# A change to a kernel

A Trainium2 kernel in raw Bass. Each change is traced through the code before it is run; then its result is given, and at the end why.

## The inputs

The reference program's inputs, by name, type and shape:

~~~text
x: float32 [16, 100, 256]
ctx_768: float32 [16, 361, 192]
L0_attn_w_qkvff: float32 [1280, 256]
L0_attn_w_gated: float32 [256, 256]
L0_attn_b_gated: float32 [256]
L0_attn_w_proj: float32 [256, 256]
L0_attn_b_proj: float32 [256]
L0_attn_gn_w: float32 [256]
L0_attn_gn_b: float32 [256]
L0_attn_w_ff: float32 [256, 512]
L0_attn_rms_w: float32 [256]
L0_xattn_Wq: float32 [256, 256]
L0_xattn_bq: float32 [256]
L0_xattn_Wk: float32 [192, 256]
L0_xattn_bk: float32 [256]
L0_xattn_Wv: float32 [192, 256]
L0_xattn_bv: float32 [256]
L0_xattn_Wo: float32 [256, 256]
L0_xattn_bo: float32 [256]
L0_ffn_Wg: float32 [8, 256]
L0_ffn_W1: float32 [8, 512, 256]
L0_ffn_W2: float32 [8, 512, 256]
L0_ffn_W3: float32 [8, 256, 512]
L1_attn_W_in: float32 [256, 4256]
L1_attn_conv_w: float32 [2176, 1, 4]
L1_attn_conv_b: float32 [2176]
L1_attn_A_log: float32 [32]
L1_attn_D_param: float32 [32]
L1_attn_dt_bias: float32 [32]
L1_attn_norm_w: float32 [2048]
L1_attn_W_out: float32 [2048, 256]
L1_xattn_Wq: float32 [256, 1024]
L1_xattn_Wk: float32 [192, 1024]
L1_xattn_Wv: float32 [192, 1024]
L1_xattn_Wo: float32 [1024, 256]
L1_xattn_bo: float32 [256]
L1_ffn_rhs: float32 [256, 256]
~~~

## The kernel

This version passes the check below. Parts that the changes do not touch are left out, as marked.

~~~python
import numpy as np
import concourse.bass as bass
from concourse import mybir
from contextlib import ExitStack
NB, T, C = 16, 100, 256
NT = NB * T
KV, CK = 361, 192
KO = (0, 120, 240)
KC = 121
EPS = 1e-5
def constants():
    f = np.float32
# ... lines 13 to 24 left out
    scale = (sv[None, :].astype(np.float64) ** power[:, None].astype(np.float64)).astype(f)
# ... lines 26 to 30 left out
    for sc in (scale, (f(1) / scale).astype(f)):
# ... lines 32 to 42 left out
        self.eng, self.sem, self.n = eng, sem, 0
    def did(self, ins):
        ins.then_inc(self.sem, 1)
        self.n += 1
        self.eng.wait_ge(self.sem, self.n)
class Banks:
# ... lines 49 to 51 left out
        self.at = {}
    def place(self, k, name):
        self.used[k] += 1
        self.at[name] = (k, self.used[k])
        return self.tensors[k]
    def of(self, name):
        return self.tensors[self.at[name][0]]
# ... lines 59 to 61 left out
    def filled(self, name):
        k, n = self.at[name]
        return self.full[k], n
    def read(self, name):
        k, n = self.at[name]
        return self.empty[k], n
    def sets(self, name):
        return self.full[self.at[name][0]], 1
    def frees(self, name):
        return self.empty[self.at[name][0]], 1
def build(nc, A, out):
    f32, bf16, f16, i32 = mybir.dt.float32, mybir.dt.bfloat16, mybir.dt.float16, mybir.dt.int32
    ACT, ALU, AX = mybir.ActivationFunctionType, mybir.AluOpType, mybir.AxisListType
    MAXALL = bass.bass_isa.ReduceOp.max
    with ExitStack() as ctx:
        def sem(n):
            return ctx.enter_context(nc.semaphore(n))
# ... lines 79 to 84 left out
        def at(reg, name, shape, dt=f32):
            size = int(np.prod(shape[1:])) * (2 if dt in (bf16, f16) else 4)
            o = pos[reg]
            pos[reg] = o + (size + 31) // 32 * 32
            assert pos[reg] <= limit[reg], (reg, name, pos[reg])
            return nc.alloc_sbuf_tensor_at(name, list(shape), dt, offset=base + o)
        def several(reg, name, n, shape, dt=f32):
            return [at(reg, f"{name}{i}", shape, dt) for i in range(n)]
        psum = ctx.enter_context(nc.psum_tensor("psum", [128, 8, 512], f32))
        B = Banks([psum[:, i, :] for i in range(8)],
                  [sem(f"full{i}") for i in range(8)], [sem(f"empty{i}") for i in range(8)])
# ... lines 96 to 114 left out
        ident = at("p", "ident_s", [128, 128])
# ... lines 116 to 227 left out
        def retention_pe(pe):
            ra = [0, 0]
            def put(name, ring=0):
                ra[ring] += 1
                ps = B.place((0, 2)[ring] + ra[ring] % 2, name)
                need(pe, B.before(name))
                return ps
# ... lines 235 to 326 left out
        def retention_dve(v, vs):
# ... lines 328 to 377 left out
                v.tensor_tensor(hd1(y_[:, 0, :]), hd1(py[0:T, 0:256]), bch(m_[:, 1, :]), ALU.subtract).then_inc(*B.frees(("py", b)))
# ... lines 379 to 397 left out
            def query_scale():
                v.wait_ge(s_w2, 64)
                v.tensor_reduce(scq[:, 0, :], wq2[:, :, :].rearrange("p k n -> p (k n)").unsqueeze(1), AX.X, ALU.max,
                                apply_absolute_value=True).then_inc(s_qmax, 1)
# ... lines 402 to 553 left out
        def expert_scale(v, vs, e):
            sc = wsc[e % 2]
# ... lines 556 to 605 left out
        def cross16_pe(pe):
            pj = [0]
            def put(name):
                pj[0] += 1
                ps = B.place(2 + pj[0] % 2, name)
                need(pe, B.before(name))
                return ps
# ... lines 613 to 683 left out
        def cross16_dve(v, vs):
# ... lines 685 to 701 left out
            for i in range(NB * 16 + 13):
# ... lines 703 to 734 left out
                r_ = rb[b % 3]
# ... lines 736 to 745 left out
                if i == 12:
                    v.wait_ge(s_g3, 32)
                    v.tensor_reduce(gsc[:, 0, :], wg3[:, :, :].rearrange("p k n -> p (k n)").unsqueeze(1), AX.X, ALU.max,
                                    apply_absolute_value=True).then_inc(s_gmax, 1)
# ... lines 750 to 764 left out
        def cross16_act(s, own):
# ... lines 766 to 772 left out
            for i in range(NB * 16 + 13):
# ... lines 774 to 785 left out
                if 0 <= j < NB * 16 and j % 4 != 3:
# ... lines 787 to 789 left out
                    s.activation(PT0[j % 4][:, :, :], B.of(("pt0", j))[0:KC, 0:3 * T].rearrange("p (j t) -> p j t", j=3), ACT.Copy).then_inc(*B.frees(("pt0", j)))
# ... lines 791 to 793 left out
                if i == 18:
                    s.wait_ge(s_gup, 1)
                    s.activation(wg3s[:, 0, :, :], wg3[:, :, :], ACT.Copy, scale=gsc[:, 5, :]).then_inc(s_ghi, 1)
# ... lines 797 to 800 left out
        def cross16_pool(g, own):
            def ready(b):
# ... lines 803 to 810 left out
                g.tensor_tensor(qb0[b % 2][:, :, :, :], QT0[b // 2 % 2][:, :, o:o + T].unsqueeze(2).to_broadcast([128, 2, 8, T]),
                                hmask[:, :].unsqueeze(1).unsqueeze(3).to_broadcast([128, 2, 8, T]), ALU.mult).then_inc(s_qb0, 1)
# ... lines 813 to 816 left out
                g.tensor_tensor(xb0[b % 2][:, :], x[:, b, :], bor0[:, :], ALU.add).then_inc(s_xb0, 1)
            ready(0)
            for i in range(NB * 16 + 13):
# ... lines 820 to 825 left out
                if i == 12:
                    g.wait_ge(s_gmax, 1)
                    g.partition_all_reduce(gsc[:, 1, :], gsc[:, 0, :], 128, MAXALL).then_inc(s_gall, 1)
# ... lines 829 to 849 left out
        s_w4, s_w4b, s_one = sem("ld_w4"), sem("ld_wout"), sem("ones_set")
        s_win = [sem("ld_win0"), sem("ld_win1")]
        s_gd, s_ge, s_hhi, s_hlo, s_wt = sem("gate_gap"), sem("gate_exp"), sem("h_hi"), sem("h_split"), sem("wt_ready")
        s_nmax, s_nall, s_nscale, s_nhi, s_nlo = (sem(n) for n in ("win_max", "win_maxall", "win_scale", "win_hi", "win_split"))
# ... lines 854 to 863 left out
        def moe_pe(pe):
# ... lines 865 to 871 left out
            last.then_inc(*B.sets("gate"))
            warm(pe, 40)
            for u in range(UNITS + 1):
                for q in range(4):
                    if u < UNITS:
# ... lines 877 to 881 left out
                        for n in range(2):
# ... lines 883 to 889 left out
                            mm(pe, ps[:, 0:400], pairs).then_inc(*B.sets(name))
                    if u > 0:
# ... lines 892 to 902 left out
                        mm(pe, ps[0:T, 0:256], pairs).then_inc(*B.sets(name))
# ... lines 904 to 913 left out
        def moe_dve(v, vs):
# ... lines 915 to 927 left out
            v.tensor_tensor(gm[:, 4, :], gm[:, 2, :], gm[:, 0, :], ALU.subtract).then_inc(s_gd, 1)
# ... lines 929 to 938 left out
            def window(p, q):
                i = p % 2
                r_ = wraw[i]
                sc = nsc[:, :, 4 * p:4 * p + len(win_parts(p))]
                if q == 1:
                    v.wait_ge(s_win[i], 16 * (p // 2 + 1))
                    if p < 8:
                        v.tensor_reduce(sc[:, 0, :], r_[:, :, :].rearrange("p k (n c) -> p n k c", n=4), AX.XY, ALU.max,
                                        apply_absolute_value=True).then_inc(s_nmax, 1)
                    else:
                        vs.did(v.tensor_reduce(sc[:, 0, 0:1], r_[:, :, 0:128].unsqueeze(1), AX.XY, ALU.max, apply_absolute_value=True))
                        v.tensor_reduce(sc[:, 0, 1:2], r_[:, :, 128:160].unsqueeze(1), AX.XY, ALU.max, apply_absolute_value=True).then_inc(s_nmax, 1)
                if q == 2:
                    v.wait_ge(s_nall, p + 1)
                    power(v, vs, sc)
                    v.tensor_scalar(sc[:, 2, 0:1], sc[:, 6, 0:1], 1.0, None, ALU.mult).then_inc(s_nscale, 1)
                if q >= 2:
                    for m, o, w in win_parts(p)[2 * (q - 2):2 * (q - 2) + 2]:
                        c = slice(512 * p + o, 512 * p + o + w)
                        v.wait_ge(s_nhi, m + 1)
                        v.scalar_tensor_tensor(win[:, 1, :, c], r_[:, :, o:o + w], nsc[:, 5, m:m + 1], win[:, 0, :, c], ALU.mult, ALU.subtract).then_inc(s_nlo, 1)
            weigh(0)
            for u in range(UNITS + 1):
                for q in range(4):
                    if u < UNITS:
                        e = u // 4
                        sc = wsc[e % 2]
# ... lines 966 to 970 left out
                        v.scalar_tensor_tensor(h32[j % 3][:, :], B.of(("up2", u, q))[:, 0:400], sc[:, 7, 0:1], sil[j % 3][:, :], ALU.mult, ALU.mult).then_inc(*B.frees(("up2", u, q)))
                        v.wait_ge(s_hhi, j + 1)
                        v.tensor_tensor(hT[u % 2][:, 1, q, :], h32[j % 3][:, :], hT[u % 2][:, 0, q, :], ALU.subtract).then_inc(s_hlo, 1)
                    if u > 0:
# ... lines 975 to 980 left out
                        v.scalar_tensor_tensor(acc[:, b, :], B.of(("dn", u - 1, q))[0:T, 0:256], wt[e % 2][:, b:b + 1], src[:, b, :],
                                               ALU.mult, ALU.add).then_inc(*B.frees(("dn", u - 1, q)))
# ... lines 983 to 1008 left out
        def moe_act(s, own):
            s.wait_ge(s_gd, 1)
            s.activation(gm[:, 5, :], gm[:, 4, :], ACT.Exp).then_inc(s_ge, 1)
            for u in range(UNITS + 1):
                for q in range(4):
                    if u < UNITS:
# ... lines 1015 to 1020 left out
                        s.activation(sil[j % 3][:, :], B.of(("up1", u, q))[:, 0:400], ACT.Silu, scale=wsc[e % 2][:, 6, 0:1]).then_inc(*B.frees(("up1", u, q)))
# ... lines 1022 to 1024 left out
                        s.activation(hT[u % 2][:, 0, q, :], h32[j % 3][:, :], ACT.Copy).then_inc(s_hhi, 1)
                    if u > 0:
# ... lines 1027 to 1034 left out
                        if u <= 9:
# ... lines 1036 to 1041 left out
                            if q >= 2:
                                for m, o, w in win_parts(p)[2 * (q - 2):2 * (q - 2) + 2]:
                                    s.wait_ge(s_nscale, p + 1)
                                    s.activation(win[:, 0, :, 512 * p + o:512 * p + o + w], wraw[i][:, :, o:o + w], ACT.Copy, scale=nsc[:, 5, m:m + 1]).then_inc(s_nhi, 1)
# ... lines 1046 to 1048 left out
        def moe_pool(g, own):
            g.memset(ones[:, :], 1.0).then_inc(s_one, 1)
            for u in range(UNITS + 1):
                for q in range(4):
                    if u > 0:
# ... lines 1054 to 1059 left out
                        if u <= 9 and q == 1:
                            sc = nsc[:, :, 4 * (u - 1):4 * (u - 1) + len(win_parts(u - 1))]
                            g.wait_ge(s_nmax, u)
                            g.partition_all_reduce(sc[:, 1, :], sc[:, 0, :], 128, MAXALL).then_inc(s_nall, 1)
# ... lines 1064 to 1090 left out
        s_w5 = [sem(f"ld_w5{m}") for m in range(4)]
        s_pad, s_wo, s_dt, s_dact, s_conv, s_xc, s_ct = (sem(n) for n in (
            "pad_set", "wout_scaled", "dt_step", "dt_act", "conv_done", "xc_ready", "cT_ready"))
        s_avg, s_avv, s_Mv, s_Mg, s_yz, s_sqd, s_sum, s_oc, s_rvar, s_rinv = (sem(n) for n in (
            "spread_pool", "spread_dve", "m_dve", "m_pool", "y_gated4", "y_squared", "y_summed", "out_added", "rms_var", "rms_inv"))
        s_5max, s_5all, s_5sc = sem("w5_max"), sem("w5_maxall"), sem("w5_scale")
# ... lines 1097 to 1115 left out
        def spread(eng, b, p, sig):
# ... lines 1117 to 1120 left out
            eng.tensor_tensor(spread_tile(b, p)[:, :, :], aa[:, b, 8 * p:8 * p + 8].unsqueeze(2).to_broadcast([T, 8, T]),
                              tri[:, 1, :].unsqueeze(1).to_broadcast([T, 8, T]), ALU.mult).then_inc(sig, 1)
        def mamba_pe(pe):
            rg = {"in": 0, "seg": 0, "tr": 0}
            def put(ring, first, name):
                rg[ring] += 1
                ps = B.place(first + rg[ring] % 2, name)
                need(pe, B.before(name))
                return ps
            def inproj(u, k):
# ... lines 1131 to 1137 left out
                mm(pe, ps[:, 0:200], [p for n in range(2) for p in xpair(n, tok, win[:, 0, n, col:col + 128], win[:, 1, n, col:col + 128])]).then_inc(*B.sets(("in", u, c)))
# ... lines 1139 to 1148 left out
            last.then_inc(*B.sets("dt"))
# ... lines 1150 to 1152 left out
            for u in range(8):
# ... lines 1154 to 1156 left out
                for n in range(8):
                    p, q = n // 2, n % 2
                    for b in (2 * u, 2 * u + 1):
                        ts = slice((b % 2) * T, (b % 2) * T + T)
                        if n == 0:
                            ps = put("tr", 4, ("G", b))
                            pe.matmul(ps[0:T, 0:T], xc[0:64, 16, ts], cT[u % 2][:, ts], start=True, stop=True).then_inc(*B.sets(("G", b)))
# ... lines 1164 to 1168 left out
                        pe.matmul(ps[0:T, 0:400], tri[:, 0, :], spread_tile(b, p)[:, 4 * q:4 * q + 4, :], start=True, stop=True).then_inc(*B.sets(("seg", b, p, q)))
                        if q == 0:
                            ps = put("tr", 4, ("xd", b, p))
                            for c in range(4):
                                last = pe.transpose(ps[0:T, c * 128:c * 128 + 128], xc[:, 4 * p + c, ts], ident[:, :])
                            last.then_inc(*B.sets(("xd", b, p)))
# ... lines 1175 to 1181 left out
                for c in range(19):
                    if u < 7 and c + 4 < 17:
                        inproj(u + 1, c + 4)
                    if c < 16:
                        cs = slice(c * 128, c * 128 + 128)
                        tok = slice(u * 200, u * 200 + 200)
                        ps = put("seg", 2, ("z", u, c))
                        mm(pe, ps[:, 0:200], [p for n in range(2) for p in xpair(n, tok, win[:, 0, n, cs], win[:, 1, n, cs])]).then_inc(*B.sets(("z", u, c)))
                    if 0 <= c - 1 < 16:
                        d = c - 1
                        ps = put("tr", 4, ("y", u, d))
# ... lines 1193 to 1201 left out
                        last.then_inc(*B.sets(("y", u, d)))
# ... lines 1203 to 1212 left out
                for bb in range(2):
                    pe.matmul(B.of(("po4", 2 * u + bb))[0:T, 256:257], sumr[u % 2][:, bb * T:bb * T + T], ones[:, :],
                              start=False, stop=True, skip_group_check=True).then_inc(*B.sets(("po4", 2 * u + bb)))
# ... lines 1216 to 1218 left out
        def mamba_dve(v, vs):
# ... lines 1220 to 1227 left out
            def conv(u, k):
# ... lines 1229 to 1231 left out
                vs.did(v.scalar_tensor_tensor(b2(cv_[:, 1, :]), xp_[:, :, 0:100], cw[:, c, 0:1], b2(cv_[:, 0, :]), ALU.mult, ALU.add))
                vs.did(v.scalar_tensor_tensor(b2(cv_[:, 0, :]), xp_[:, :, 1:101], cw[:, c, 1:2], b2(cv_[:, 1, :]), ALU.mult, ALU.add))
                v.scalar_tensor_tensor(b2(xc[:, c, :]), xp_[:, :, 2:102], cw[:, c, 2:3], b2(cv_[:, 0, :]), ALU.mult, ALU.add).then_inc(s_conv, 1)
# ... lines 1235 to 1239 left out
            def times_g(b, n):
# ... lines 1241 to 1244 left out
                v.tensor_tensor(Mb[b % 2][:, h0:h0 + 4, :], Mb[b % 2][:, h0:h0 + 4, :], Gm[b % 2][:, :].unsqueeze(1).to_broadcast([T, 4, T]), ALU.mult).then_inc(s_Mv, 1)
            def close4(b):
                r_ = rb[b % 3]
                v.wait_ge(s_rinv, b + 1)
                v.scalar_tensor_tensor(r_[:, :], B.of(("po4", b))[0:T, 0:256], rs[b % 4][:, 1:2], x[:, b, :], ALU.mult, ALU.add).then_inc(*B.frees(("po4", b)))
                v.wait_ge(*B.read(("po4", b)))
                ln_stats(v, vs, 3 * NB + b, r_[:, :])
# ... lines 1252 to 1254 left out
            v.scalar_tensor_tensor(r0.rearrange("p (b h) -> p b h", h=32), B.of("dt")[0:T, 0:512].rearrange("p (b h) -> p b h", h=32),
                                   nsc[0:T, 6, 33:34], hb(hrow[:, 1, :]), ALU.mult, ALU.add).then_inc(*B.frees("dt"))
            v.wait_ge(s_dact, 3)
            v.tensor_scalar(arow[:, 1, :], arow[:, 0, :], -1.0, None, ALU.mult)
            v.tensor_scalar(w0, r1, 1.0, None, ALU.add).then_inc(s_dt, 1)
            v.wait_ge(s_dt, 1)
            vs.did(v.tensor_scalar(w1, w0, -1.0, 1e-30, ALU.add, ALU.add))
            v.wait_ge(s_dact, 4)
            vs.did(v.reciprocal(w0, w1))
            vs.did(v.scalar_tensor_tensor(w1, r2, 1e-30, w0, ALU.add, ALU.mult))
            vs.did(v.tensor_tensor(w0, w1, r1, ALU.mult))
            vs.did(v.scalar_tensor_tensor(dtb[:, :, :].rearrange("p b h -> p (b h)"), r0, 0.0, w0, ALU.max, ALU.add))
# ... lines 1267 to 1271 left out
            for u in range(8):
                if u:
                    v.wait_ge(*B.filled(("y", u - 1, 15)))
                for n in range(8):
                    p, q = n // 2, n % 2
                    for b in (2 * u, 2 * u + 1):
# ... lines 1278 to 1288 left out
                        if q == 0:
                            v.wait_ge(*B.filled(("xd", b, p)))
                            v.tensor_tensor(xd[b % 2][:, 512 * p:512 * p + 512].rearrange("p (h d) -> p h d", d=64),
                                            B.of(("xd", b, p))[0:T, :].rearrange("p (h d) -> p h d", d=64),
                                            dtb[:, b, 8 * p:8 * p + 8].unsqueeze(2).to_broadcast([T, 8, 64]), ALU.mult).then_inc(*B.frees(("xd", b, p)))
# ... lines 1294 to 1306 left out
                for c in range(19):
                    if u < 7 and 1 <= c and c + 3 < 17:
                        conv(u + 1, c + 3)
                    if 0 <= c - 1 < 16:
# ... lines 1311 to 1316 left out
                        v.scalar_tensor_tensor(y_[:, :], xcT[u % 2][:, d, :], dcol[:, 0, d:d + 1], B.of(("y", u, d))[:, 0:200], ALU.mult, ALU.add).then_inc(*B.frees(("y", u, d)))
# ... lines 1318 to 1320 left out
                    if u == 7 and 8 <= c < 12:
                        m = c - 8
                        v.wait_ge(s_w5[m], 16)
                        v.tensor_reduce(sc5[:, 0, m:m + 1], raw5[:, m:m + 1, :], AX.X, ALU.max, apply_absolute_value=True).then_inc(s_5max, 1)
# ... lines 1325 to 1327 left out
                for bb in range(2):
                    b = 2 * u + bb
                    v.wait_ge(*B.filled(("po4", b)))
                    v.tensor_scalar(rs[b % 4][:, 0:1], B.of(("po4", b))[0:T, 256:257], 1.0 / 2048, EPS, ALU.mult, ALU.add).then_inc(s_rvar, 1)
# ... lines 1332 to 1339 left out
        def mamba_act(s, own):
# ... lines 1341 to 1344 left out
            s.activation(r1, r1, ACT.Exp, scale=-1.0).then_inc(s_dact, 1)
# ... lines 1346 to 1349 left out
            def conv_in(u, k):
# ... lines 1351 to 1355 left out
                s.activation(xp[j % 3][:, :, 3:103], ps[:, 0:200].rearrange("p (b t) -> p b t", b=2), ACT.Copy, scale=nsc[:, 6, 16 + c:17 + c])
                s.activation(cv[j % 3][:, 0, :], ps[:, 0:200], ACT.Identity, bias=cw[:, c, 4:5], scale=cw3[:, c:c + 1]).then_inc(*B.frees(("in", u, c)))
# ... lines 1358 to 1373 left out
            for u in range(8):
# ... lines 1375 to 1388 left out
                for c in range(19):
# ... lines 1390 to 1395 left out
                    if c < 16:
# ... lines 1397 to 1399 left out
                        s.activation(zr[c % 4][:, :], B.of(("z", u, c))[:, 0:200], ACT.Silu, scale=nsc[:, 6, c:c + 1]).then_inc(*B.frees(("z", u, c)))
# ... lines 1401 to 1409 left out
        def mamba_pool(g, own):
            for i in range(3):
                g.memset(xp[i][:, :, 0:3], 0.0).then_inc(s_pad, 1)
            for u in range(8):
                for n in range(8):
                    for b in (2 * u, 2 * u + 1):
                        if n % 4 == 1:
# ... lines 1417 to 1419 left out
                            g.tensor_tensor(Mb[b % 2][:, h0:h0 + 4, :], Mb[b % 2][:, h0:h0 + 4, :], Gm[b % 2][:, :].unsqueeze(1).to_broadcast([T, 4, T]), ALU.mult).then_inc(s_Mg, 1)
# ... lines 1421 to 1427 left out
                for d in range(16):
# ... lines 1429 to 1434 left out
                    else:
                        g.wait_ge(s_sum, 16 * u + d)
                        g.tensor_tensor(sm[:, :], sm[:, :], sqr[d % 4][:, :], ALU.add).then_inc(s_sum, 1)
                    if u == 7 and d == 11:
                        g.wait_ge(s_5max, 4)
                        g.partition_all_reduce(sc5[:, 1, :], sc5[:, 0, :], 128, MAXALL).then_inc(s_5all, 1)
# ... lines 1441 to 1451 left out
        wo5 = at("w", "wo5", [128, 2, 8, C], f16)
        MAGIC = 12582912.0
        region("5", R0, whole)
        w5c = at("5", "w5c", [128, 4])
# ... lines 1456 to 1466 left out
        qxb = several("5", "qxb", 2, [T, C], bf16)
        qxT = several("5", "qxT", 2, [128, 2, T], bf16)
        rq = several("5", "rq", 2, [T, C])
# ... lines 1470 to 1476 stand in the diff
        P1 = several("5", "P1_", 4, [T, 2, KV])
        PT1 = several("5", "PT1_", 4, [KC, 3, T])
        st1 = several("5", "st1_", 2, [T, 3, 16])
        assert pos["5"] <= whole - 33024
        OT1 = several("5", "OT1_", 2, [128, 2, 8, T], f16)
        xb1 = several("5", "xb1_", 2, [T, C])
        bor1 = at("5", "bor1", [T, C])
        s_ctx1, s_out = [sem("ld_ctx1_0"), sem("ld_ctx1_1")], [sem(f"st_out{i}") for i in range(4)]
# ... lines 1485 to 1492 stand in the diff
            if b > 1:
                sp.wait_ge(s_c5lo, b - 1)
            sp.dma_start(ctx1[b % 2][:, :, :], A["ctxD"][b]).then_inc(s_ctx1[b % 2], 16)
# ... lines 1496 to 1513 left out
        PAIRS = NB * 8
# ... lines 1515 to 1523 left out
        def cross64_pe(pe):
            pj = [0]
            def put(name):
                pj[0] += 1
                ps = B.place(4 + pj[0] % 2, name)
                need(pe, B.before(name))
                return ps
# ... lines 1531 to 1535 left out
            def piece(b, kind, c):
                ps = put((kind, b, c))
                s_ = cts[b % 2]
# ... lines 1539 to 1546 left out
                if kind == "k":
                    if c == 0:
                        pe.wait_ge(s_c5lo, b + 1)
                    last = mm(pe, ps[:, 0:KV], products(wk5, slice(c * 128, c * 128 + 128), s_, slice(0, KV), False))
                if kind == "v":
# ... lines 1552 to 1557 stand in the diff
                if p == 0:
                    pe.wait_ge(*B.read(("q", b - b % 2, 3)))
                    pe.wait_ge(*B.read(("k", b, 7)))
                for m in range(2):
# ... lines 1562 to 1564 left out
                    pe.matmul(ps[0:T, 0:KV], QT1[b // 2 % 2][hs, p, ts], KT1[b % 2][hs, p, :], start=True, stop=True).then_inc(*B.sets(name))
            def turn(j, m):
# ... lines 1567 to 1571 left out
                for n in range(3):
                    last = pe.transpose(ps[0:KC, n * T:n * T + T], P1[j % 4][:, m, KO[n]:KO[n] + KC], ident[0:T, 0:T])
                last.then_inc(*B.sets(("pt5", h)))
            def values(j):
# ... lines 1576 to 1590 left out
                last.then_inc(*(B.sets(name) if p % 4 == 3 else (s_av5, 1)))
            pe.wait_ge(s_qwb, 2)
            pe.wait_ge(s_idb, 1)
            for k in range(2):
                ps = put(("rw", k))
                for n in range(2):
                    last = pe.transpose(ps[:, 0:128].bitcast(bf16)[:, n * 128:n * 128 + 128], qwb[:, n, k * 128:k * 128 + 128], idb[:, :])
                last.then_inc(*B.sets(("rw", k)))
            ps = put("srow")
            pe.wait_ge(s_scb, 1)
# ... lines 1601 to 1610 stand in the diff
                    scores(i)
                for kind, c in parts[:cut]:
                    piece(b1, kind, c)
                if 0 <= i - 2 < PAIRS:
# ... lines 1615 to 1617 left out
                if 0 <= i - 3 < PAIRS:
                    values(i - 3)
                if 0 <= i - 2 < PAIRS:
                    turn(i - 2, 1)
                b, r = divmod(i - 11, 8)
                if 0 <= b < NB:
                    if r == 0:
                        ps = put(("wo5", b))
                        pe.wait_ge(*B.read(("av5", b, 0)))
                        pe.wait_ge(*B.read(("av5", b, 1)))
                        pairs = [p for k in range(8) for p in three(OT1[b % 2][:, 0, k, :], OT1[b % 2][:, 1, k, :], wo5[:, 0, k, :], wo5[:, 1, k, :])]
                        mm(pe, ps[0:T, 0:256], pairs).then_inc(*B.sets(("wo5", b)))
                    if r == 3:
                        ps = put(("qt", b))
# ... lines 1632 to 1634 left out
                        last.then_inc(*B.sets(("qt", b)))
                    if r == 4:
                        ps = put(("pq", b))
# ... lines 1638 to 1640 left out
                        mm(pe, ps[0:T, 0:256], [(qxT[b % 2][:, k, :], wb[:, k, :]) for k in range(2)]).then_inc(*B.sets(("pq", b)))
# ... lines 1642 to 1649 left out
        def scores2(i):
            k = 2 * (i % 2)
            return psum[0:T, k:k + 2, 0:KV]
        def cross64_dve(v, vs):
            def low(w, m):
                up = sc5[:, 5, m:m + 1]
                v.scalar_tensor_tensor(w[:, 1, :], raw5[:, m, 0:1024], up, w[:, 0, :], ALU.mult, ALU.subtract).then_inc(s_w5lo, 1)
# ... lines 1657 to 1674 stand in the diff
                        v.wait_ge(*B.filled(("sc5", 16 * b - 33)))
                    v.wait_ge(*B.filled((kind, b, c)))
                    v.tensor_copy(QT1[b // 2 % 2][:, 2 * c:2 * c + 2, :], B.of((kind, b, c))[:, 0:400].rearrange("p (m t) -> p m t", m=2)).then_inc(*B.frees((kind, b, c)))
            v.wait_ge(s_w5hi, 1)
            low(wk5, 0)
            v.wait_ge(s_w5hi, 2)
            v.scalar_tensor_tensor(wq5[:, 1, :, :].rearrange("p k n -> p (k n)"), raw5[:, 2, :], sc5[:, 5, 2:3], wq5[:, 0, :, :].rearrange("p k n -> p (k n)"), ALU.mult, ALU.subtract).then_inc(s_w5lo, 1)
# ... lines 1682 to 1684 left out
            v.scalar_tensor_tensor(wo5[:, 1, :, :].rearrange("p k n -> p (k n)"), raw5[:, 3, :], sc5[:, 5, 3:4], wo5[:, 0, :, :].rearrange("p k n -> p (k n)"), ALU.mult, ALU.subtract).then_inc(s_w5lo, 1)
            vs.did(v.tensor_tensor(w5c[:, 2:3], sc5[:, 3, 2:3], sc5[:, 3, 0:1], ALU.mult))
            v.tensor_scalar(w5c[:, 0:1], w5c[:, 2:3], 2.0 ** -33, None, ALU.mult)
            vs.did(v.tensor_tensor(w5c[:, 3:4], sc5[:, 3, 1:2], sc5[:, 3, 3:4], ALU.mult))
            v.tensor_scalar(w5c[:, 1:2], w5c[:, 3:4], 2.0 ** -15, None, ALU.mult).then_inc(s_w5c, 1)
            v.tensor_copy(idb[:, :], ident[:, :]).then_inc(s_idb, 1)
            v.wait_ge(s_rhs, 16)
            vs.did(v.tensor_reduce(rm[:, 0, :], rT[:, :, :], AX.X, ALU.max, apply_absolute_value=True))
            vs.did(v.tensor_scalar(rm[:, 1, :], rm[:, 0, :], 1e-12, 1.0 / 127.0, ALU.max, ALU.mult))
            vs.did(v.reciprocal(rm[:, 2, :], rm[:, 1, :]))
            v.tensor_copy(scb[:, :, 0:T], rm[:, 1, :].unsqueeze(2).to_broadcast([128, 2, T])).then_inc(s_scb, 1)
            for k in range(2):
                vs.did(v.tensor_scalar(qw[:, k, :], rT[:, k, :], rm[:, 2, k:k + 1], MAGIC, ALU.mult, ALU.add))
                vs.did(v.tensor_scalar(qw[:, k, :], qw[:, k, :], MAGIC, 127.0, ALU.subtract, ALU.min))
                v.tensor_scalar(qwb[:, k, :], qw[:, k, :], -127.0, None, ALU.max).then_inc(s_qwb, 1)
            for k in range(2):
                v.wait_ge(*B.filled(("rw", k)))
                v.tensor_copy(wb[:, k, :], B.of(("rw", k))[:, 0:128].bitcast(bf16)).then_inc(*B.frees(("rw", k)))
            v.wait_ge(*B.filled("srow"))
# ... lines 1704 to 1710 stand in the diff
            for i in range(PAIRS + 9):
                if i < PAIRS:
                    b, p = divmod(i, 8)
                    v.wait_ge(*B.filled(("sc5", 2 * i)))
                    v.wait_ge(*B.filled(("sc5", 2 * i + 1)))
                    v.tensor_reduce(st1[b % 2][:, 0, 2 * p:2 * p + 2], scores2(i), AX.X, ALU.max, negate=True).then_inc(s_max5, 1)
                if 0 <= i - 1 < PAIRS:
                    b, p = divmod(i - 1, 8)
# ... lines 1719 to 1734 stand in the diff
                    v.tensor_tensor(OT1[b % 2][:, 1, 4 * n:4 * n + 4, :], B.of(("av5", b, n))[:, 0:400].rearrange("p (c t) -> p c t", c=4),
                                    OT1[b % 2][:, 0, 4 * n:4 * n + 4, :], ALU.subtract).then_inc(*B.frees(("av5", b, n)))
                if 0 <= i - 2 < PAIRS:
                    d, s_ = turned5(v, 2 * (i - 2) + 1)
                    v.tensor_copy(d, s_).then_inc(*B.frees(("pt5", 2 * (i - 2) + 1)))
                b, r = divmod(i - 11, 8)
                if not 0 <= b < NB:
                    continue
# ... lines 1743 to 1751 stand in the diff
                    vs.did(ln_norm(v, 64 + 2 * b, r_[:, :], x[:, b, :]))
                    vs.did(v.tensor_reduce(sc6[:, 0, b:b + 1], x[:, b, :], AX.X, ALU.max, apply_absolute_value=True))
                    vs.did(v.tensor_scalar(sc6[:, 1, b:b + 1], sc6[:, 0, b:b + 1], 1e-12, 1.0 / 127.0, ALU.max, ALU.mult))
                    vs.did(v.reciprocal(sc6[:, 2, b:b + 1], sc6[:, 1, b:b + 1]))
                if r == 2:
                    vs.did(v.tensor_scalar(q_[:, :], x[:, b, :], sc6[:, 2, b:b + 1], 127.0, ALU.mult, ALU.min))
                    vs.did(v.tensor_scalar(q_[:, :], q_[:, :], -127.0, MAGIC, ALU.max, ALU.add))
                    if b > 1:
                        v.wait_ge(*B.filled(("qt", b - 2)))
                    v.tensor_scalar(qxb[b % 2][:, :], q_[:, :], MAGIC, None, ALU.subtract).then_inc(s_quant, 1)
                if r == 4:
# ... lines 1763 to 1765 left out
                    vs.did(v.tensor_tensor(rq[b % 2][:, :], rq[b % 2][:, :], x[:, b, :], ALU.add))
# ... lines 1767 to 1770 left out
                    ln_norm(v, 65 + 2 * b, rq[b % 2][:, :], ob[b % 4][:, :]).then_inc(s_ob, 1)
        def cross64_act(s, own):
            def k1024(m):
                return raw5[:, m, :].rearrange("p (k n) -> p k n", k=2)
# ... lines 1775 to 1790 stand in the diff
                        s.wait_ge(s_zc, 2)
                    if c == 0 and b > 1:
                        s.wait_ge(*B.filled(("av5", b - 2, 1)))
                    s.wait_ge(*B.filled((kind, b, c)))
                    s.activation(VV1[b % 2][:, j, 512 * n:512 * n + 512], B.of((kind, b, c))[0:KC, 0:512], ACT.Copy, scale=zcol[0:KC, z:z + 1]).then_inc(*B.frees((kind, b, c)))
            s.activation(wk5[:, 0:3:2, :], k1024(0), ACT.Copy, scale=sc5[:, 5, 0:1]).then_inc(s_w5hi, 1)
            s.activation(wq5[:, 0, :, :], k1024(2), ACT.Copy, scale=sc5[:, 5, 2:3]).then_inc(s_w5hi, 1)
            s.activation(wv5[:, 0:3:2, :], k1024(1), ACT.Copy, scale=sc5[:, 5, 1:2]).then_inc(s_w5hi, 1)
            s.activation(wo5[:, 0, :, :].rearrange("p k n -> p (k n)"), raw5[:, 3, :], ACT.Copy, scale=sc5[:, 5, 3:4]).then_inc(s_w5hi, 1)
            ctx_hi(0)
            ctx_hi(1)
            for kind, c in prep5(0):
                piece(0, kind, c)
            for i in range(PAIRS + 9):
                if 0 <= i - 1 < PAIRS:
# ... lines 1806 to 1810 left out
                    for m in range(2):
                        h = 2 * p + m
                        s.activation(P1[j % 4][:, m, :], B.of(("sc5", 2 * j + m))[0:T, 0:KV], ACT.Exp, bias=st1[b % 2][:, 0, h:h + 1],
# ... lines 1814 to 1817 left out
                    piece(b1, kind, c)
                if 0 <= i - 2 < PAIRS:
                    d, s_ = turned5(s, 2 * (i - 2))
# ... lines 1821 to 1827 stand in the diff
                    if b > 1 and n == 0:
                        s.wait_ge(*B.filled(("wo5", b - 2)))
                    s.wait_ge(*B.filled(("av5", b, n)))
                    s.activation(OT1[b % 2][:, 0, 4 * n:4 * n + 4, :], B.of(("av5", b, n))[:, 0:400].rearrange("p (c t) -> p c t", c=4), ACT.Copy).then_inc(s_ot5, 1)
                b, r = divmod(i - 11, 8)
                if r == 3 and 0 <= b < NB:
                    if b > 1:
                        s.wait_ge(*B.filled(("pq", b - 2)))
# ... lines 1836 to 1856 stand in the diff
                if b == 0:
                    g.wait_ge(s_b1, 16)
                g.tensor_tensor(xb1[b % 2][:, :], x[:, b, :], bor1[:, :], ALU.add).then_inc(s_xb1, 1)
# ... lines 1860 to 1868 stand in the diff
                    b, p = divmod(j, 8)
                    g.wait_ge(s_rec5, j + 1)
# ... lines 1871 to 1881 stand in the diff
                if r == 0 and 0 <= b < NB:
                    ln_rstd(g, 64 + 2 * b)
                if r == 4 and 0 <= b < NB:
# ... lines 1885 to 1902 left out
        def _(s):
            own = Steps(s, s_own["act"])
            retention_act(s, own)
            cross16_act(s, own)
            moe_act(s, own)
            mamba_act(s, own)
            cross64_act(s, own)
        @block.gpsimd
        def _(g):
            own = Steps(g, s_own["pool"])
            retention_pool(g, own)
            cross16_pool(g, own)
            moe_pool(g, own)
            mamba_pool(g, own)
            cross64_pool(g, own)
# ... lines 1918 to 1924 left out
def layout(i):
# ... lines 1926 to 1932 left out
    a["ctxT"] = np.ascontiguousarray(f["ctx_768"].transpose(0, 2, 1).reshape(NB, 2, 96, KV).transpose(0, 2, 1, 3))
# ... lines 1934 to 1967 left out
    a["ctxD"] = np.ascontiguousarray(f["ctx_768"].transpose(0, 2, 1)[:, rows].reshape(NB, 2, 128, KV).transpose(0, 2, 1, 3))
    a["wo5"] = kt(f["L1_xattn_Wo"])
# ... lines 1970 to 1985 left out
~~~

## The check

Each version is built for the chip and then run in the instruction-level simulator with its race detector on. The run must end, and the outputs must be finite and agree with the reference within bounds. A version can fail by a data race, a semaphore race, a deadlock, NaN or inf, wrong values, a read of memory that it has not written, or a refusal by the build. The simulator fills memory that was never written with NaN and refuses most reads of bytes that still belong to an earlier tile.

## Change 1, to the kernel above

~~~diff
--- before.py
+++ after.py
@@ -1470,7 +1470,9 @@
         ob = several("5", "ob", 4, [T, C])
         ctx1 = several("5", "ctx1_", 2, [128, 2, KV])
         cts = several("5", "cts", 2, [128, 2, 2, KV], f16)
-        csc = several("5", "csc", 4, [128, 10, 1])
+        csc = several("5", "csc", 4, [128, 4])
+        cr = several("5", "cr", 2, [1, 8])
+        one1 = at("5", "one1", [1, 128])
         QT1 = several("5", "QT1_", 2, [128, 8, 200])
         KT1 = several("5", "KT1_", 2, [128, 8, KV])
         VV1 = several("5", "VV1_", 2, [KC, 3, 1024])
@@ -1485,8 +1487,7 @@
         s_b1, s_rhs, s_ob = sem("ld_bias1"), sem("ld_rhs"), sem("out_ready")
         s_w5hi, s_w5lo, s_w5c, s_zc, s_qwb, s_idb, s_scb = (sem(n) for n in (
             "w5_hi", "w5_split", "w5_consts", "zcol_set", "rhs_quant", "idb_set", "rhs_scale"))
-        s_c5max, s_c5all, s_c5rec, s_c5up, s_c5g, s_c5hi, s_c5lo = (sem(n) for n in (
-            "ctx_max", "ctx_maxall", "ctx_recip", "ctx_up", "ctx_factors", "ctx_hi", "ctx_split"))
+        s_c5max, s_c5rec, s_c5hi, s_c5lo = (sem(n) for n in ("ctx_max", "ctx_factors", "ctx_hi", "ctx_split"))
         s_max5, s_rec5, s_norm5, s_av5, s_ot5, s_xb1, s_quant = (sem(n) for n in (
             "max5", "recip5", "p5_normed", "av5", "ot5_hi", "xb1_ready", "x_quant"))
         def ctx_load(sp, b):
@@ -1552,6 +1553,15 @@
                     j, n = c // 2, c % 2
                     last = mm(pe, ps[0:KC, 0:512], products(wv5, slice(512 * n, 512 * n + 512), s_, slice(KO[j], KO[j] + KC), True))
                 last.then_inc(*B.sets((kind, b, c)))
+            def ctx_turn(b):
+                ps = put(("cm", b))
+                pe.wait_ge(s_c5max, b + 1)
+                pe.transpose(ps[0:1, 0:128], csc[b % 4][:, 0:1], ident[:, :]).then_inc(*B.sets(("cm", b)))
+            def ctx_spread(b):
+                ps = put(("cb", b))
+                pe.wait_ge(s_zc, 3)
+                pe.wait_ge(s_c5rec, b + 1)
+                pe.matmul(ps[:, 0:3], one1[:, :], cr[b % 2][:, 4:7], start=True, stop=True).then_inc(*B.sets(("cb", b)))
             def scores(i):
                 b, p = divmod(i, 8)
                 ts = slice((b % 2) * T, (b % 2) * T + T)
@@ -1601,10 +1611,18 @@
             for n in range(2):
                 last = pe.matmul(ps[0:T, n * 128:n * 128 + 128], scb[:, n, 0:T], ident[:, :], start=True, stop=True)
             last.then_inc(*B.sets("srow"))
+            for b in range(2):
+                ctx_turn(b)
+            for b in range(2):
+                ctx_spread(b)
             pe.wait_ge(s_w5lo, 6)
             for kind, c in prep5(0):
                 piece(0, kind, c)
             for i in range(PAIRS + 9):
+                if i // 8 + 2 < NB and i % 8 == 2:
+                    ctx_turn(i // 8 + 2)
+                if i // 8 + 2 < NB and i % 8 == 4:
+                    ctx_spread(i // 8 + 2)
                 b1, parts = slot5(i)
                 cut = (len(parts) + 1) // 2
                 if i < PAIRS:
@@ -1657,18 +1675,26 @@
                 v.scalar_tensor_tensor(w[64:128, 2, :], raw5[64:128, m, 1024:2048], sc5[64:128, 5, m:m + 1], w[64:128, 2, :], ALU.mult, ALU.subtract).then_inc(s_w5lo, 1)
             def ctx_max(b):
                 v.wait_ge(s_ctx1[b % 2], 16 * (b // 2 + 1))
+                v.tensor_reduce(csc[b % 4][:, 0:1], ctx1[b % 2][:, :, :].rearrange("p k n -> p (k n)").unsqueeze(1), AX.X, ALU.max,
+                                apply_absolute_value=True).then_inc(s_c5max, 1)
+            def ctx_factors(b):
+                r = cr[b % 2]
+                v.wait_ge(*B.filled(("cm", b)))
+                v.tensor_reduce(r[:, 0:1], B.of(("cm", b))[0:1, 0:128].unsqueeze(1), AX.X, ALU.max).then_inc(*B.frees(("cm", b)))
+                v.wait_ge(*B.read(("cm", b)))
+                vs.did(v.tensor_scalar(r[:, 1:2], r[:, 0:1], 1e-9, None, ALU.max))
+                vs.did(v.tensor_scalar(r[:, 2:3].bitcast(i32), r[:, 1:2].bitcast(i32), 0x7F800000, None, ALU.bitwise_and))
+                vs.did(v.reciprocal(r[:, 3:4], r[:, 2:3]))
+                v.tensor_scalar(r[:, 4:5], r[:, 3:4], 1024.0, None, ALU.mult)
+                v.tensor_scalar(r[:, 5:7], w5c[0:1, 0:2], r[:, 2:3], None, ALU.mult).then_inc(s_c5rec, 1)
+            def ctx_take(b):
                 if b > 3:
-                    v.wait_ge(s_c5g, b - 3)
-                v.tensor_reduce(csc[b % 4][:, 0, :], ctx1[b % 2][:, :, :].rearrange("p k n -> p (k n)").unsqueeze(1), AX.X, ALU.max,
-                                apply_absolute_value=True).then_inc(s_c5max, 1)
-            def ctx_recip(b):
-                sc = csc[b % 4]
-                v.wait_ge(s_c5all, b + 1)
-                vs.did(v.tensor_scalar(sc[:, 3, :].bitcast(i32), sc[:, 2, :].bitcast(i32), 0x7F800000, None, ALU.bitwise_and))
-                v.reciprocal(sc[:, 4, :], sc[:, 3, :]).then_inc(s_c5rec, 1)
+                    v.wait_ge(*B.read(("k", b - 4, 7)))
+                v.wait_ge(*B.filled(("cb", b)))
+                v.tensor_copy(csc[b % 4][:, 1:4], B.of(("cb", b))[:, 0:3]).then_inc(*B.frees(("cb", b)))
             def ctx_lo(b):
                 v.wait_ge(s_c5hi, b + 1)
-                v.scalar_tensor_tensor(cts[b % 2][:, 1, :, :], ctx1[b % 2][:, :, :], csc[b % 4][:, 5, :], cts[b % 2][:, 0, :, :], ALU.mult, ALU.subtract).then_inc(s_c5lo, 1)
+                v.scalar_tensor_tensor(cts[b % 2][:, 1, :, :], ctx1[b % 2][:, :, :], csc[b % 4][:, 1:2], cts[b % 2][:, 0, :, :], ALU.mult, ALU.subtract).then_inc(s_c5lo, 1)
             def piece(b, kind, c):
                 if kind == "q":
                     if c == 0 and b > 2:
@@ -1704,7 +1730,11 @@
             v.tensor_copy(srow[:, :], B.of("srow")[0:T, 0:256]).then_inc(*B.frees("srow"))
             for b in range(2):
                 ctx_max(b)
-                ctx_recip(b)
+            for b in range(2):
+                ctx_factors(b)
+            for b in range(2):
+                ctx_take(b)
+            for b in range(2):
                 ctx_lo(b)
             for kind, c in prep5(0):
                 piece(0, kind, c)
@@ -1719,16 +1749,18 @@
                     for m in range(2):
                         v.wait_ge(*B.read(("sc5", 2 * i - 2 + m)))
                     v.reciprocal(st1[b % 2][:, 2, 2 * p:2 * p + 2], st1[b % 2][:, 1, 2 * p:2 * p + 2]).then_inc(s_rec5, 1)
+                if i < PAIRS and i // 8 + 2 < NB:
+                    if i % 8 == 1:
+                        ctx_max(i // 8 + 2)
+                    if i % 8 == 2:
+                        ctx_factors(i // 8 + 2)
+                    if i % 8 == 4:
+                        ctx_take(i // 8 + 2)
+                    if i % 8 == 7:
+                        ctx_lo(i // 8 + 2)
                 b1, parts = slot5(i)
                 for kind, c in parts:
                     piece(b1, kind, c)
-                if i < PAIRS and i // 8 + 2 < NB:
-                    if i % 8 == 1:
-                        ctx_max(i // 8 + 2)
-                    if i % 8 == 3:
-                        ctx_recip(i // 8 + 2)
-                    if i % 8 == 5:
-                        ctx_lo(i // 8 + 2)
                 if 0 <= i - 3 < PAIRS and (i - 3) % 4 == 3:
                     b, n = divmod((i - 3) // 4, 2)
                     v.wait_ge(s_ot5, 2 * b + n + 1)
@@ -1743,9 +1775,8 @@
                 r_, q_ = rb[b % 3], qx[b % 2]
                 if r == 0:
                     v.wait_ge(s_xb1, b + 1)
-                    v.wait_ge(s_c5g, b + 1)
                     v.wait_ge(*B.filled(("wo5", b)))
-                    v.scalar_tensor_tensor(r_[:, :], B.of(("wo5", b))[0:T, 0:256], csc[b % 4][0:T, 8, :], xb1[b % 2][:, :], ALU.mult, ALU.add).then_inc(*B.frees(("wo5", b)))
+                    v.scalar_tensor_tensor(r_[:, :], B.of(("wo5", b))[0:T, 0:256], csc[b % 4][0:T, 3:4], xb1[b % 2][:, :], ALU.mult, ALU.add).then_inc(*B.frees(("wo5", b)))
                     v.wait_ge(*B.read(("wo5", b)))
                     ln_stats(v, vs, 64 + 2 * b, r_[:, :])
                 if r == 1:
@@ -1775,16 +1806,14 @@
             def ctx_hi(b):
                 if b > 1:
                     s.wait_ge(*B.filled(("v", b - 2, 5)))
-                s.wait_ge(s_c5up, b + 1)
-                s.activation(cts[b % 2][:, 0, :, :], ctx1[b % 2][:, :, :], ACT.Copy, scale=csc[b % 4][:, 5, :]).then_inc(s_c5hi, 1)
+                s.wait_ge(*B.read(("cb", b)))
+                s.activation(cts[b % 2][:, 0, :, :], ctx1[b % 2][:, :, :], ACT.Copy, scale=csc[b % 4][:, 1:2]).then_inc(s_c5hi, 1)
             def piece(b, kind, c):
                 if kind == "k":
-                    if c == 0:
-                        s.wait_ge(s_c5g, b + 1)
                     if c == 0 and b > 1:
                         s.wait_ge(*B.filled(("sc5", 16 * b - 17)))
                     s.wait_ge(*B.filled((kind, b, c)))
-                    s.activation(KT1[b % 2][:, c, :], B.of((kind, b, c))[:, 0:KV], ACT.Copy, scale=csc[b % 4][:, 7, :]).then_inc(*B.frees((kind, b, c)))
+                    s.activation(KT1[b % 2][:, c, :], B.of((kind, b, c))[:, 0:KV], ACT.Copy, scale=csc[b % 4][:, 2:3]).then_inc(*B.frees((kind, b, c)))
                 if kind == "v":
                     j, n, z = c // 2, c % 2, min(c // 2, 1)
                     if b == 0 and c == 0:
@@ -1821,7 +1850,7 @@
                     s.activation(d, s_, ACT.Copy).then_inc(*B.frees(("pt5", 2 * (i - 2))))
                 for kind, c in parts[cut:]:
                     piece(b1, kind, c)
-                if i < PAIRS and i % 8 == 4 and i // 8 + 2 < NB:
+                if i < PAIRS and i % 8 == 6 and i // 8 + 2 < NB:
                     ctx_hi(i // 8 + 2)
                 if 0 <= i - 3 < PAIRS and (i - 3) % 4 == 3:
                     b, n = divmod((i - 3) // 4, 2)
@@ -1836,21 +1865,6 @@
                     s.wait_ge(*B.filled(("qt", b)))
                     s.activation(qxT[b % 2][:, :, :], B.of(("qt", b))[:, 0:T].bitcast(bf16).rearrange("p (c t) -> p c t", c=2), ACT.Copy).then_inc(*B.frees(("qt", b)))
         def cross64_pool(g, own):
-            def ctx_all(b):
-                sc = csc[b % 4]
-                g.wait_ge(s_c5max, b + 1)
-                if b > 3:
-                    g.wait_ge(*B.read(("wo5", b - 4)))
-                own.did(g.partition_all_reduce(sc[:, 1, :], sc[:, 0, :], 128, MAXALL))
-                g.tensor_scalar(sc[:, 2, :], sc[:, 1, :], 1e-9, None, ALU.max).then_inc(s_c5all, 1)
-            def ctx_up(b):
-                sc = csc[b % 4]
-                g.wait_ge(s_c5rec, b + 1)
-                g.tensor_scalar(sc[:, 5, :], sc[:, 4, :], 1024.0, None, ALU.mult).then_inc(s_c5up, 1)
-                if b == 0:
-                    g.wait_ge(s_w5c, 1)
-                g.tensor_tensor(sc[:, 7, :], sc[:, 3, :], w5c[:, 0:1], ALU.mult)
-                g.tensor_tensor(sc[:, 8, :], sc[:, 3, :], w5c[:, 1:2], ALU.mult).then_inc(s_c5g, 1)
             def with_bias(b):
                 if b > 1:
                     g.wait_ge(*B.read(("wo5", b - 2)))
@@ -1860,9 +1874,7 @@
             g.memset(zcol[:, :], 2.0 ** -15).then_inc(s_zc, 1)
             g.wait_ge(s_zc, 1)
             g.memset(zcol[0:1, 1:2], 0.0).then_inc(s_zc, 1)
-            for b in range(2):
-                ctx_all(b)
-                ctx_up(b)
+            g.memset(one1[:, :], 1.0).then_inc(s_zc, 1)
             for i in range(PAIRS + 9):
                 if 0 <= i - 1 < PAIRS:
                     j = i - 1
@@ -1871,11 +1883,6 @@
                     g.tensor_tensor(P1[j % 4][:, :, :], P1[j % 4][:, :, :], st1[b % 2][:, 2, 2 * p:2 * p + 2].unsqueeze(2).to_broadcast([T, 2, KV]), ALU.mult).then_inc(s_norm5, 1)
                 if i < PAIRS:
                     b, p = divmod(i, 8)
-                    if b + 2 < NB:
-                        if p == 1:
-                            ctx_all(b + 2)
-                        if p == 3:
-                            ctx_up(b + 2)
                     if p == 7:
                         with_bias(b)
                 b, r = divmod(i - 11, 8)
~~~

### Trace

**Step 1. The diff, hunk by hunk.**
- 1470: `csc` goes from four [128,10,1] to four [128,4]. New are `cr` (two [1,8]) and `one1` [1,128], all in region "5" ahead of `QT1`.
- 1485: semaphores for maxall, up and g go. `s_c5max`, `s_c5rec`, `s_c5hi`, `s_c5lo` stay.
- 1552: PE gains `ctx_turn` and `ctx_spread`, each with a `put` on banks 4/5.
- 1601: PE calls both for b=0,1 before `prep5(0)`, then at i%8==2 and 4.
- 1657: DVE gets `ctx_max`, `ctx_factors`, `ctx_take`; `ctx_lo` scales by column 1.
- 1704, 1719: DVE order is max, factors, take, lo; in the loop at i%8 = 1, 2, 4, 7, ahead of the pieces.
- 1743: the wo5 scale is column 3, and its `s_c5g` wait goes.
- 1775, 1821: ACT `ctx_hi` waits for `B.read(("cb", b))` and moves to i%8==6; the k piece loses its `s_c5g` wait.
- 1836, 1860, 1871: Pool loses `ctx_all` and `ctx_up` and gains `g.memset(one1[:, :], 1.0).then_inc(s_zc, 1)`.

**Step 2. Space.** `csc` was 4 × 64 = 256 bytes and is 4 × 32 = 128. `cr` adds 64 and `one1` 512: 704 against 256, so 448 more. Lines 1456 to 1466 and the bases are left out, so the total for `assert pos["5"] <= whole - 33024` cannot be formed.

**Step 3. Operand legality.** The transpose takes [128,1] fp32 to `ps[0:1, 0:128]` against a 128×128 identity. The matmul has K=1, M=128, N=3, fp32 into one bank with `start=True`. DVE reads PSUM as its only tensor input, in fp32. All `cr` operands, and `w5c[0:1, 0:2]`, start at partition 0. No Pool instruction touches PSUM. The reduce output [1,1] matches [1,1,128] over X. The bit mask uses the same int32 view as before.

**Step 4. Values.** Max over 128 partitions, then 1e-9 floor, mask, reciprocal, ×1024: the old formula. `cr` columns 4, 5, 6 are up, w5c0·g and w5c1·g. They reach `csc` columns 1, 2, 3, read by hi/lo, by k and by wo5 respectively. The Trainium skill's TensorE page gives `lhsT.T @ rhs`, so a row of ones copies each value to 128 partitions. The factors are products of masked exponents and powers of two, so multiplying by 1.0 has nothing to round.

**Step 5. Does DVE read `w5c` before it is complete?** Pool's wait on `s_w5c` is gone, and DVE has none. Between the write and `ctx_factors(0)` stand `vs.did(v.tensor_reduce(rm...` and several further completed steps. DVE is a strict FIFO, and each `did` waits for completion of a later DVE instruction. Those waits close the read-after-write.

**Step 6. `cr` hazards.** `r[:, 0:1]` is followed by `v.wait_ge(*B.read(("cm", b)))`; the next three steps use `vs.did`. Column 4 carries no increment, but columns 5:7 follow it on the FIFO and raise `s_c5rec`; PE waits for b+1. For reuse, factors(2) at i=2 overwrites `cr[0]`, but take(0) already waited for filled cb 0. In mid-run, factors(9) at i=58 follows take(7) at i=44.

**Step 7. `csc` hazards.** Column 0 of b is read only by the transpose; factors(b) waits for filled cm before max(b+4), so the removed guard is not needed there. Columns 1:4: take(4), at i=20, waits `B.read(("k", 0, 7))`, covering ACT's last k read. ACT's hi(0) read was covered when lo(0) waited on `s_c5hi`. DVE's wo5(0) read is at i=11, with `ln_stats` and `vs.did` steps before i=20. The value for wo5(4), i=43, survives until take(8) at i=52.

**Step 8. The removed `s_c5g` waits.** ACT's k scale follows hi(b) on the same queue, which waited `B.read(("cb", b))`: exactly the take that writes columns 1:4. DVE's wo5 scale follows lo(b), which waited for `s_c5hi` b+1, itself after that take. Both reads are ordered with the write.

**Step 9. Ring at the start.** Placements are rw0, rw1, srow, cm0, cm1, cb0, cb1. cm0 needs rw1 freed, cm1 needs srow freed; DVE does both before `ctx_max`. cb0 needs cm0 freed by factors(0), and cb1 needs cm1 freed by factors(1), which waits only for filled cm1. Take(0) and take(1) follow. `s_zc` 3 comes from Pool without a PE wait. ACT reaches hi(0) after four weight activations DVE has already been served by. No cycle.

**Step 10. Ring in the loop.** At i=2 PE places cm2 before `scores(2)`. It needs `s_c5max` 3, from DVE trip 1, which asks for scores of trip 1 at most. A later piece may need cm2 freed: DVE trip 2 first needs scores(2), already issued ahead of the pieces, and ACT's exp of pair 1. At i=4 cb2 needs `s_c5rec` 3 from DVE trip 2. ACT hi(2) at i=6 needs take at trip 4; DVE lo(2) at i=7 needs that hi. The wait for `filled(("sc5", 16 * b - 17))` in ACT's k piece suggests k of batch 2 starts no earlier than about trip 7; `slot5` is left out. Even at trip 7, PE issues `scores(7)` before pieces, so DVE can reach lo(2). wo5 at i%8==3 is freed at DVE's trip 3. The final spread, b=15, is at i=108; PE's loop stops calling at i=112, matching DVE and ACT.

**Step 11. Input buffers.** The load of batch b waits for lo(b-2). Lo(2) now falls at i=7 and max(4) at i=17, so the load has time and depends on neither. `cts` overwrite keeps `filled(("v", b - 2, 5))`.

**Step 12. `s_zc`.** ACT's wait for 2 can be met by the second zcol increment, with one1's as third. Both are successive Pool instructions on partition 0, hence on one Q7 core, whose queue is FIFO; the later cannot finish first.

**Step 13. Does `one1` land on bytes the mamba stage still uses?** Pool formerly reached region "5" scale tiles only after `s_c5max`. Now `one1` is written after zcol with no cross-engine wait. PE's last output projection could still be reading. The deciding items are the mamba tile offsets and Pool's tail at lines 1441 to 1451, both left out. Pool calls `ln_rstd` in cross64; if mamba's tail does so too, it follows the last po4. This stays open, with no printed conflict.

**Step 14. Weighing.** Values, ring order, reuse and removed waits all close on printed lines. The riskiest new access is the `one1` memset over reused space; its PE read is closed by `pe.wait_ge(s_zc, 3)`, while its predecessor bytes rest on unseen lines. The riskiest access wholly in print is the `csc` columns 1:4 overwrite, closed by `B.read(("k", b - 4, 7))`. The forecast is a pass, with a data race at `one1` as the main alternative.

Verdict before the run: it passes the check (chance of passing: 73 in 100).

### Result

The version passed the check. It also gave the right result on a Trainium2 chip.

## Why change 1 passed

A near version deadlocked:

~~~text
DeadlockException: Deadlock detected!
simulate(): machine quiescent with 50 timeline(s) still parked — deadlock:
  core 0 I-13049: parked on SemWait { wait: SyncWait { sync_type: semaphore, id: 112, ant_name: Some("empty4"), wait_mode: sem_ge_imm, wait_value: Some(449), wait_reg: None }, receive_overhead_ns: 29 }
  core 0 I-24984: parked on SemWait { wait: SyncWait { sync_type: semaphore, id: 104, ant_name: Some("full4"), wait_mode: sem_ge_imm, wait_value: Some(450), wait_reg: None }, receive_overhead_ns: 7 }
~~~

From that version to this one:

~~~diff
--- before.py
+++ after.py
@@ -1750,7 +1750,4 @@
                         v.wait_ge(*B.read(("sc5", 2 * i - 2 + m)))
                     v.reciprocal(st1[b % 2][:, 2, 2 * p:2 * p + 2], st1[b % 2][:, 1, 2 * p:2 * p + 2]).then_inc(s_rec5, 1)
-                b1, parts = slot5(i)
-                for kind, c in parts:
-                    piece(b1, kind, c)
                 if i < PAIRS and i // 8 + 2 < NB:
                     if i % 8 == 1:
@@ -1762,4 +1759,7 @@
                     if i % 8 == 7:
                         ctx_lo(i // 8 + 2)
+                b1, parts = slot5(i)
+                for kind, c in parts:
+                    piece(b1, kind, c)
                 if 0 <= i - 3 < PAIRS and (i - 3) % 4 == 3:
                     b, n = divmod((i - 3) // 4, 2)
~~~

The easiest place to break was the two-bank ring of `ps = B.place(4 + pj[0] % 2, name)`. The new `("cm", b)` and `("cb", b)` banks are freed only by DVE, and PE places them before the same trip's pieces. The second placement after such a bank returns to it, and `need(pe, B.before(name))` waits until DVE has freed it. DVE also consumes the q pieces, each after `v.wait_ge(*B.filled((kind, b, c)))`.

This version calls `ctx_factors` and `ctx_take` before `piece(b1, kind, c)` on DVE. The DVE calls then follow PE's placement order, and the bank is freed first. `scores(i)` precedes the pieces on PE, and `scores2` reads banks 0 to 3, so DVE's earlier score waits can be met.

The near version differs only in running the pieces first. Its message shows one wait for `empty4` at 449 and another for `full4` at 450. By the code's counters, use 450 of bank 4 needs use 449 freed. Likely PE was placing a q piece, while DVE waited for that piece with the freeing `ctx_factors` or `ctx_take` behind it. The message names neither engines nor tiles. The rule comes from the code: in-order queues sharing a ring must free a bank before waiting for its next use.

The trace in hindsight. The forecast was right. Step 10 decided it for `cm`: the later piece needs cm2 freed, and DVE needs only `scores(2)`, issued ahead of the pieces, and ACT's exp of pair 1. It did not run the same check for `cb` against the trip 4 pieces, nor name DVE's call order as the protection.

Step 11 is false in "depends on neither". The load of batch 4 waits `sp.wait_ge(s_c5lo, b - 1)`, which is 3, the value that lo(2) reaches. It does depend on lo(2).

Steps 2 and 13 rested on left-out lines, and step 10 guessed at `slot5`. The pass settles the space assert, and shows no race at `one1` in the simulator.

To carry over. When new tiles join a PSUM ring that PE fills in program order, check that the engine that frees them does so before it waits for any later tile that reuses the same bank.
